# A change to a kernel

A Trainium2 kernel in raw Bass. Each change is traced through the code before it is run; then its result is given, and at the end why.

## The inputs

From the reference program:

~~~python
kernel_name = 'mk_decoder_preln_d4_seqx_r8_30cd80'
~~~

The reference program's inputs, by name, type and shape:

~~~text
x: float32 [8, 128, 256]
ctx_2048: float32 [8, 128, 256]
mask_BxS2_if1: int32 [8, 128]
mask_BxS2_bk0: bool [8, 128]
L0_attn_Wu: float32 [256, 256]
L0_attn_bu: float32 [256]
L0_attn_Wv: float32 [256, 256]
L0_attn_bv: float32 [256]
L0_attn_Wg1: float32 [64, 256]
L0_attn_bg1: float32 [64]
L0_attn_Wg2: float32 [256, 64]
L0_attn_bg2: float32 [256]
L0_attn_conv_w: float32 [256, 1, 3]
L0_attn_conv_b: float32 [256]
L0_xattn_w: float32 [256]
L0_xattn_u: float32 [256]
L0_ffn_router_w: float32 [32, 256]
L0_ffn_gate_w: float32 [32, 96, 256]
L0_ffn_up_w: float32 [32, 96, 256]
L0_ffn_down_w: float32 [32, 256, 96]
L1_attn_Wq: float32 [256, 256]
L1_attn_Wk: float32 [256, 64]
L1_attn_Wv: float32 [256, 64]
L1_attn_Wo: float32 [256, 256]
L1_xattn_wq: float32 [256, 2048]
L1_xattn_wk: float32 [256, 512]
L1_xattn_wv: float32 [256, 512]
L1_xattn_wo: float32 [2048, 256]
L1_xattn_wk_ctx: float32 [256, 512]
L1_xattn_wv_ctx: float32 [256, 512]
L1_xattn_q_norm_w: float32 [128]
L1_xattn_k_norm_w: float32 [128]
L1_ffn_gate_w: float32 [256, 8]
L1_ffn_gate_b: float32 [8]
L1_ffn_expert_w: float32 [8, 256, 256]
L1_ffn_expert_b: float32 [8, 256]
L2_attn_W_in: float32 [256, 1288]
L2_attn_conv_w: float32 [768, 4]
L2_attn_conv_b: float32 [768]
L2_attn_dt_bias: float32 [8]
L2_attn_A_log: float32 [8]
L2_attn_D_param: float32 [8]
L2_attn_norm_w: float32 [512]
L2_attn_W_out: float32 [512, 256]
L2_xattn_w_q: float32 [256, 256]
L2_xattn_w_k: float32 [64, 256]
L2_xattn_w_v: float32 [64, 256]
L2_xattn_w_o: float32 [256, 256]
L2_xattn_b_o: float32 [256]
L2_ffn_w_gate: float32 [1024, 256]
L2_ffn_w_up: float32 [1024, 256]
L2_ffn_w_down: float32 [256, 1024]
L3_attn_in_proj_w: float32 [2112, 256]
L3_attn_conv1d_weight: float32 [1536, 1, 4]
L3_attn_conv1d_bias: float32 [1536]
L3_attn_z_bias: float32 [512]
L3_attn_D: float32 [64]
L3_attn_out_proj_w: float32 [256, 512]
L3_ffn_Wr: float32 [16, 256]
L3_ffn_br: float32 [16]
L3_ffn_W1: float32 [1024, 256]
L3_ffn_W2: float32 [256, 1024]
~~~

## The kernel

This version passes the check below. Parts that the changes do not touch are left out, as marked.

~~~python
from contextlib import ExitStack
import numpy as np
import concourse.bass as bass
from concourse import mybir
P = 128
NB = 8
D = 256
N = NB * P
G = 512
BANKS = 8
NEG = -1e30
LOW, IMM = -3.0e38, -3.3e38
ALU = mybir.AluOpType
ACT = mybir.ActivationFunctionType
AX = mybir.AxisListType
# ... lines 16 to 35 left out
UNITS = NB * 8
ROUNDS = -(-UNITS // 3)
# ... lines 38 to 44 left out
QUANT_AT = (54, 57, 60, 63)
SUMS_AT = 7
ARENA_A = 5632
ARENA_B = 12288
V_WINDOWS = sum(W_L1A.values())
# ... lines 50 to 141 left out
def heads_plan(sums_at=None):
    l = []
    for r in range(ROUNDS + 5):
# ... lines 145 to 150 stand in the diff
            l += [("qt", 0)]
        l += [("o", bp) for bp in range(4) if (16 * bp + 15) // 3 + 4 == r]
# ... lines 153 to 160 left out
def round_of(r):
    return range(3 * r, min(3 * r + 3, UNITS)) if r >= 0 else ()
# ... lines 163 to 178 left out
def banks(plan):
    job_of, bank_of, use_of, uses, turn = {}, [], [], [0] * BANKS, 0
    for layer, keys in plan.items():
        kept = []
        for key in keys:
# ... lines 184 to 192 left out
def build(nc, a, out):
    plan = plans()
    job_of, bank_of, use_of = banks(plan)
    with ExitStack() as ctx:
        def sb(name, cols, dt=F32):
            return ctx.enter_context(nc.sbuf_tensor(name, [P, cols], dt))
        def sem(name):
            return ctx.enter_context(nc.semaphore(name))
        cst_at, ncst = offsets(CST)
        vec_at, nvec = offsets(VEC)
        cst_t, vec_t = sb("cst", ncst), sb("vec", nvec)
        X = sb("X", NB * D)
        XN = sb("XN", NB * D)
        XT = sb("XT", 2 * N)
        C = sb("C", NB * D)
        CT = sb("CT", 2 * N)
        WA, WB = sb("WA", ARENA_A), sb("WB", ARENA_B)
# ... lines 210 to 214 left out
        def cst(name, p0=0, p1=P):
            return cst_t[p0:p1, slice(*cst_at[name])]
# ... lines 217 to 225 left out
        bank_free = [sem(f"bank_free{i}") for i in range(BANKS)]
        cst_in, x_in, ctx_in = sem("cst_in"), [sem(f"x_in{g}") for g in range(2)], sem("ctx_in")
        ident_in, vec_in, pick_ready = sem("ident_in"), sem("vec_in"), sem("pick_ready")
        windows_zero = sem("windows_zero")
# ... lines 230 to 235 left out
        parked = [sem(f"parked{i}") for i in range(3)]
# ... lines 237 to 249 left out
        act_to_dve, dve_to_act = Handoff("act_to_dve"), Handoff("dve_to_act")
        dve_to_pool, pool_to_dve, pool_own = Handoff("dve_to_pool"), Handoff("pool_to_dve"), sem("pool_own")
# ... lines 252 to 257 stand in the diff
        weight_sums, weight_scales, weights_ready = sem("weight_sums"), sem("weight_scales"), sem("weights_ready")
        gate_squares, gate_roots = Handoff("gate_squares"), Handoff("gate_roots")
        squares_to_pool, rms_to_dve = Handoff("squares_to_pool"), Handoff("rms_to_dve")
# ... lines 261 to 265 left out
        def stepper(name):
            own, latest = Handoff(name), []
            def step(to=own):
                if isinstance(to, int):
                    latest[:] = [bank_free[bank_of[to]], use_of[to] + 1]
# ... lines 271 to 275 left out
        dve_step, dve_last = stepper("dve_own")
        act_step, act_last = stepper("act_own")
        def bank(j, rows=P, cols=G):
            return PS[0:rows, bank_of[j] * G:bank_of[j] * G + cols]
        def full(j):
            return bank_full[bank_of[j]], use_of[j] + 1
        def freed(j):
            return bank_free[bank_of[j]], use_of[j] + 1
        block = ctx.enter_context(nc.Block())
        MAGIC = float(3 << 22)
        def r3(ap, b):
            return ap.rearrange("p (a b) -> p a b", b=b)
        def xt(c, lo, hi, T=None):
            return (T or XT)[:, c * N + lo:c * N + hi]
        sm = lambda lo, n: small[:, lo:lo + n]
        head_power = sm(832, 16)
        def W(arena, sizes, name, lo=0, hi=None, p1=P, base=0):
# ... lines 293 to 295 left out
        def wk(lo, n, p0=0, p1=P):
            return work[p0:p1, lo:lo + n]
        def wkb(lo, n, p0=0, p1=P):
# ... lines 299 to 304 left out
        parts, parts_t, pick = wkb(16384, NB * 96), wkb(16896, N, 0, 96), wkb(17408, 1024, 0, 96)
        def l0f_w(q):
            return wk(8192 + (q % 2) * N, N)
        def l0f_h(m):
# ... lines 309 to 315 stand in the diff
            return wk(6144, 2048) if i == 3 else WB[:, 4128 + i * 2048:4128 + (i + 1) * 2048]
        ctx_w = wk(15360, 2048)
        def ctx_keys(b):
            return WA[:, (b % 2) * G:(b % 2 + 1) * G]
        def ctx_out(n):
            return WA[:, 1024 + (n % 3) * G:1024 + (n % 3 + 1) * G]
# ... lines 322 to 327 left out
        def l0x_tiles(c):
            return tuple(wk(4096 + (4 * c + i) * N, N) for i in range(4))
# ... lines 330 to 333 left out
            return wk(10240 + (u % 8) * G, G)
        def l3a_rate(i):
# ... lines 336 to 341 stand in the diff
            return wk(9216 + (2 * c + g) * G, G)
        def l3a_xa(i):
            return C[0:64, i * G:(i + 1) * G]
# ... lines 345 to 355 left out
        def l2f_normed(g):
            return C[:, 0:1024] if g == 0 else XN[:, 1024:2048]
        def l2f_whole(g):
            return C[:, 1024:1536].bitcast(BF16) if g == 0 else wkb(8704, 1024)
        def l2f_xt(g):
            return C[:, 1536:2048].bitcast(BF16) if g == 0 else wkb(9216, 1024)
# ... lines 362 to 384 left out
        def _(sp):
# ... lines 386 to 389 left out
            sp.dma_start(r3(X[:, 0:N], D), a["x"][0:4].rearrange("b t d -> t b d")).then_inc(x_in[0], 16)
            sp.dma_start(cst("ident"), a["cst"][:, slice(*cst_at["ident"])]).then_inc(ident_in, 16)
            sp.dma_start(r3(X[:, N:2 * N], D), a["x"][4:8].rearrange("b t d -> t b d")).then_inc(x_in[1], 16)
            load(WA, "l0a", wa_in)
            sp.dma_start(vec_t[:, :], a["vec"]).then_inc(vec_in, 16)
            sp.dma_start(r3(C[:, :], D), a["ctx"].rearrange("b t d -> t b d")).then_inc(ctx_in, 16)
# ... lines 396 to 420 left out
            sp.wait_ge(*full(last("l1a")))
# ... lines 422 to 430 left out
            load(WA, "l1f", wa_in)
# ... lines 432 to 436 left out
            for layer, free_by, arena, s in (("l2x", "l1f", WA, wa_in), ("l2f", "l2a", WB, wb_in),
                                             ("l3a", "l2x", WA, wa_in), ("l3f", "l2f", WB, wb_in)):
# ... lines 439 to 441 left out
            sp.dma_start(r3(C[:, :], D), a["ctx"].rearrange("b t d -> t b d")).then_inc(ctx_in, 16)
            for bp in range(4):
                sp.wait_ge(x_final, bp + 1)
                sp.dma_start(out[2 * bp:2 * bp + 2].rearrange("b t d -> t b d"), r3(X[:, bp * G:(bp + 1) * G], D)).then_inc(y_out, 16)
# ... lines 446 to 452 stand in the diff
            nc.gpsimd.memset(head_power, -0.5).then_inc(pool_own, 1)
            pool.wait_ge(pool_own, 2)
# ... lines 455 to 466 left out
            for part in range(3):
                lo = 32 * part
                if part:
# ... lines 470 to 476 stand in the diff
            pool.wait_ge(tables_ready, 2)
            for c in range(2):
                one = cst("ident", 0, 64)[:, 32 * c:32 * c + 32].rearrange("p (a d) -> p a d", d=8)
# ... lines 480 to 489 left out
            for q in range(QUADS):
                pool.wait_ge(exp_in[q % QUAD_SLOTS], 80 * (q // QUAD_SLOTS + 1))
                if q >= 2:
                    pool.wait_ge(*full(job_of["l0f", "up", 3 * q - 4, 1]))
# ... lines 494 to 496 left out
            for k, n in enumerate(("k", "ks")):
                for c in range(2):
# ... lines 499 to 504 stand in the diff
                t = r3(pool_rot, P)
                bc = lambda ap, lo, n: ap[lo:lo + n, :].unsqueeze(1).to_broadcast([n, 4, P])
# ... lines 507 to 518 left out
            for w in range(8):
# ... lines 520 to 528 left out
                if w == 0:
                    pool.sem_inc(turned.sem, turned.give())
# ... lines 531 to 535 left out
                pool_steps[0] += 1
                pool.wait_ge(pool_own, pool_steps[0])
                nc.gpsimd.tensor_tensor(sm(640 + lo, 16), sm(768 + lo, 16), head_power, ALU.pow).then_inc(head_roots.sem, head_roots.give())
# ... lines 539 to 545 stand in the diff
            nc.gpsimd.tensor_copy(tri_halves[64:128, :], cst("tri", 64, 128)[:, 64:128]).then_inc(halves_ready, 1)
            pool.wait_ge(halves_ready, 2)
            for b in range(NB):
                pool.wait_ge(gate_squares.sem, gate_squares.next())
                nc.gpsimd.tensor_scalar(sm(144 + b, 1), sm(144 + b, 1), 1.0 / 512, 1e-5, ALU.mult, ALU.add).then_inc(pool_own, 1)
                pool_steps[0] += 1
# ... lines 552 to 557 stand in the diff
                w = W(WB, W_L2F, n)
                for step in range(3):
                    if done:
                        pool.wait_ge(weights_ready, done)
                    if step == 0:
                        ins = nc.gpsimd.tensor_scalar(w, w, sm(139 + i, 1), MAGIC, ALU.mult, ALU.add)
                    elif step == 1:
                        ins = nc.gpsimd.tensor_scalar(w, w, MAGIC - 1.0, MAGIC + 1.0, ALU.max, ALU.min)
                    else:
# ... lines 567 to 577 stand in the diff
                nc.gpsimd.tensor_tensor(rstd, t, sm(112, 4), ALU.pow).then_inc(pool_to_dve.sem, pool_to_dve.give())
                pool.wait_ge(pool_to_dve.sem, pool_to_dve.given)
                next_step(nc.gpsimd.tensor_tensor(t, var, rstd, ALU.mult))
# ... lines 581 to 623 left out
            pool.wait_ge(*full(job_of["l3a", "ln", 1, 1]))
# ... lines 625 to 628 left out
            for i in range(4):
                nc.gpsimd.memset(l3a_x(i), 0.0).then_inc(windows_zero, 1)
            for g in range(2):
                if g:
                    pool.wait_ge(*full(job_of["l3a", "yb", 0, 7]))
                for i in range(4):
                    lo = 14336 + (4 * g + i) * 64
                    nc.gpsimd.tensor_copy(r3(wk(10240 + i * G, G), 8), wk(lo, 64).unsqueeze(2).to_broadcast([P, 64, 8])).then_inc(rates_ready, 1)
                for u in range(32):
                    n = 32 * g + u
                    if n >= 4:
                        pool.wait_ge(*full(job_of["l3a", "seg", (n - 4) // 32, (n - 4) % 32]))
                    steps = dt_exchanged[:, n * 8:n * 8 + 8] if n % 2 else wk(14336 + n * 8, 8)
                    nc.gpsimd.tensor_tensor(r3(l3a_step(n), 64), steps.unsqueeze(2).to_broadcast([P, 8, 64]),
                                            tri_halves.unsqueeze(1).to_broadcast([P, 8, 64]), ALU.mult).then_inc(half_steps.sem, half_steps.give())
# ... lines 644 to 646 left out
        def _(pe):
            latest = [0]
            def begin(*key):
                j = latest[0] = job_of[key]
                if use_of[j]:
                    pe.wait_ge(bank_free[bank_of[j]], use_of[j])
                return bank(j)
            def end(ins, *key):
                ins.then_inc(bank_full[bank_of[job_of[key] if key else latest[0]]], 1)
# ... lines 656 to 701 left out
            def heads(layer, wo, pad):
                kbd = r3(wk(0, 8 * N), N)
                for key in heads_plan(SUMS_AT if layer == "l2x" else None):
# ... lines 705 to 712 left out
                    if key[0] == "s":
                        if key[1] % 3:
                            continue
                        units = round_of(key[1] // 3)
                        if layer == "l1a" and UNITS // 2 in units:
# ... lines 718 to 720 left out
                        for u, o in zip(units, os):
# ... lines 722 to 724 left out
                            else:
                                mm(r3(o, P), identb[:, :], pad[:, b * P:(b + 1) * P].unsqueeze(1).to_broadcast([P, 4, P]), True, False)
                        for u, o in zip(units, os):
                            r, b, c = 32 * (u % 4), u // 8, u // 4 % 2
                            end(mm(r3(o, P), XN[r:r + 32, c * N + b * P:c * N + (b + 1) * P],
# ... lines 730 to 732 left out
                    if key[0] == "t":
                        pe.wait_ge(*freed(J(layer, "s", key[1])))
                        for i in range(4):
                            ins = nc.tensor.transpose(o[:, i * P:(i + 1) * P],
                                                      wk(12288 + (key[1] % 8) * G + i * P, P), cst("ident"))
# ... lines 738 to 757 stand in the diff
                                ins = mm(o[:, i * D:(i + 1) * D], XT[:, lo:lo + P],
                                         wo[:, c * D:(c + 1) * D], c == 0, c == 1)
# ... lines 760 to 768 left out
            w = lambda n, *k, **kw: W(WA, W_L0A, n, *k, **kw)
# ... lines 770 to 773 left out
            for rc in range(2):
                if rc == 1:
                    pe.wait_ge(ctx_in, 16)
                    transposes("l0a", "ctx", C, False)
# ... lines 778 to 813 left out
                        ins = nc.tensor.transpose(o[:, kv * P:(kv + 1) * P], ctx_keys(x)[:, kv * P:(kv + 1) * P], cst("ident"))
# ... lines 815 to 832 left out
            for m in range(CHUNKS + 1):
                if m < CHUNKS:
                    q, part = m // 3, m % 3
# ... lines 836 to 900 left out
            for t in range(-4, 35):
# ... lines 902 to 961 left out
                if 3 <= t:
                    x = t - 3
                    o = begin("l1x", "o", x)
                    pe.wait_ge(*freed(J("l1x", "pv", x)))
# ... lines 966 to 974 left out
                        ins = nc.tensor.transpose(o[:, b * P:(b + 1) * P], head_sums[:, b * P:(b + 1) * P], cst("ident"))
# ... lines 976 to 1020 left out
                    ins = nc.tensor.transpose(o[:, cc * P:(cc + 1) * P], wk(cc * N + b * P, P), cst("ident"))
# ... lines 1022 to 1035 left out
                        ins = nc.tensor.transpose(o[:, cc * P:(cc + 1) * P], wk(10240 + x * G + cc * P, P), cst("ident"))
# ... lines 1037 to 1133 left out
                        ins = nc.tensor.transpose(o[:, cc * P:(cc + 1) * P], wk(cc * G + i * P, P), cst("ident"))
# ... lines 1135 to 1207 left out
                    ins = nc.tensor.transpose(o[:, i * P:(i + 1) * P], wk(g * G + i * P, P), cst("ident"))
# ... lines 1209 to 1251 left out
        def _(act):
            J = lambda *k: job_of[k]
            f = nc.scalar.activation
            def evac(layer, tag, T, cs, halves=(0, 1)):
                for g in halves:
                    for c in cs:
                        j = J(layer, tag, g, c)
                        act.wait_ge(*full(j))
                        f(xt(c, g * G, (g + 1) * G, T), bank(j), ACT.Copy).then_inc(*act_step(j))
            def evac_logits(layer, tag):
                j = J(layer, tag)
                act.wait_ge(*full(j))
                f(logits(layer), bank(j)[:, 0:256], ACT.Copy).then_inc(*act_step(j))
# ... lines 1265 to 1279 left out
            for rc in range(2):
                if rc == 1:
                    evac("l0a", "ctx", CT, (0, 1))
                for g in range(2):
                    j = J("l0a", "gate", rc, g)
                    act.wait_ge(*full(j))
                    f(wk(1024 + rc * N + g * G, G), bank(j), ACT.Sigmoid, bias=vec("bg2", rc)).then_inc(*act_step(act_to_dve))
                    act.wait_ge(*act_last())
                    act.sem_inc(bank_free[bank_of[j]], 1)
# ... lines 1289 to 1298 left out
            def evict_to(j, scale=None):
# ... lines 1300 to 1304 left out
                if scale is None:
                    f(ctx_out(n), bank(j), ACT.Copy).then_inc(*act_step(j))
                else:
                    f(ctx_out(n), bank(j), ACT.Copy, scale=scale).then_inc(*act_step(j))
                act.wait_ge(*act_last())
                act.sem_inc(to_park.sem, to_park.give())
            for b in range(NB + 2):
# ... lines 1312 to 1319 left out
                if 1 <= b <= NB:
# ... lines 1321 to 1326 left out
                    act.wait_ge(*act_last())
                    act.sem_inc(bank_free[bank_of[j]], 1)
# ... lines 1329 to 1334 left out
            for m in range(CHUNKS):
# ... lines 1336 to 1341 left out
                if m == 0:
                    j = J("l0f", "wt")
                    act.wait_ge(*full(j))
                    f(parts_t, bank(j, 96).bitcast(BF16), ACT.Copy).then_inc(*act_step(j))
                for q in range(QUADS):
                    if m == max(0, 3 * q - 1):
                        for g in range(2):
# ... lines 1349 to 1352 left out
                            f(l0f_w(q)[:, g * G:(g + 1) * G], bank(j), ACT.Copy).then_inc(*act_step(j))
            def values(layer):
# ... lines 1355 to 1362 stand in the diff
            def block_keys(layer, c, g, src, *to):
                for i in range(4):
                    f(wk((4 * c + i) * N + g * G, G), src, ACT.Copy, scale=cst("blk")[:, i:i + 1]).then_inc(*act_step(*(to if i == 3 else ())))
            def input_norm(g):
                act.wait_ge(input_roots.sem, input_roots.next())
                for i in range(4):
                    b = 4 * g + i
                    f(l2f_normed(g)[:, i * D:(i + 1) * D], X[:, b * D:(b + 1) * D], ACT.Identity,
# ... lines 1371 to 1374 left out
            def quantised_evac(layer, g):
                j = J(layer, "qt", g)
                act.wait_ge(*full(j))
                f(l2f_xt(g), bank(j).bitcast(BF16), ACT.Copy).then_inc(*act_step(j))
            def heads(layer):
                for key in heads_plan(SUMS_AT if layer == "l2x" else None):
                    if key[0] == "ws":
                        continue
                    if key[0] == "qt":
                        quantised_evac("l2x", 0)
                        continue
                    if layer == "l2x" and key[0] == "s" and key[1] == QUANT_AT[0]:
                        input_norm(0)
                    if layer == "l2x" and key[0] == "s" and key[1] == QUANT_AT[3]:
                        input_whole(0)
                    u, j = key[1], J(layer, *key)
                    if layer == "l2x" and key[0] == "s" and key[1] in (3, 9, 15):
# ... lines 1392 to 1395 left out
                        f(WB[:, 9216:9216 + 2048], W(WB, W_L2F, ("gate", "up", "down")[i]), ACT.Abs, accum_out=sm(128 + i, 1)).then_inc(weight_sums, 1)
                    if key[0] == "s":
# ... lines 1398 to 1403 stand in the diff
                    elif key[0] == "t" and u % 2 == 0:
                        act.wait_ge(*full(j))
                        if u >= 8:
                            act.wait_ge(*full(J(layer, "pv", (u - 8) // 4)))
                        f(wk(8192 + (u % 8) * G, G), bank(j), ACT.Copy).then_inc(*act_step(j))
            def queries_to_sbuf(g):
                for c in range(2):
                    j = J("l1a", "q", c, g)
                    act.wait_ge(*full(j))
                    f(l1a_q(c, g), bank(j), ACT.Copy).then_inc(*act_step(queries_out))
            def spread_keys(g):
                for c in range(2):
                    j = J("l1a", "kr", c, g)
                    act.wait_ge(*full(j))
                    block_keys("l1a", c, g, bank(j), j)
            normalise(0)
            evac("l1a", "ln", XT, (0,), (0,))
            normalise(1)
            queries_to_sbuf(0)
            evac("l1a", "ln", XT, (0,), (1,))
# ... lines 1424 to 1427 left out
            act.wait_ge(*act_last())
            act.sem_inc(act_to_pe.sem, act_to_pe.give())
            heads("l1a")
            ln("l1x")
            for t in range(-4, 34):
                w, r = t // 4 + 1, t % 4
                if 0 <= t < 32:
                    for s_ in range(2):
# ... lines 1436 to 1444 left out
                        act.wait_ge(*act_last())
                        act.sem_inc(bank_free[bank_of[j]], 1)
                if w < 8:
                    if r == 0:
# ... lines 1449 to 1454 left out
                        f(l1x_k(w, 1), r3(bank(j), P), ACT.Copy).then_inc(*act_step())
                        f(l1x_sq(0), bank(j), ACT.Square).then_inc(*act_step(act_to_dve if turned_by_dve(w, "k") else to_turn))
                        act.wait_ge(*act_last())
                        act.sem_inc(bank_free[bank_of[j]], 1)
                    if r == sums_of_keys_at(w):
# ... lines 1460 to 1462 left out
                        act.wait_ge(*act_last())
                        act.sem_inc(bank_free[bank_of[j]], 1)
                    for hh in queries_at(w, r):
# ... lines 1466 to 1469 left out
                        f(l1x_q(w, hh), bank(j), ACT.Copy).then_inc(*act_step())
                        f(l1x_sq(1 + hh), bank(j), ACT.Square).then_inc(*act_step(act_to_dve if turned_by_dve(w, hh) else to_turn))
                        act.wait_ge(*act_last())
                        act.sem_inc(bank_free[bank_of[j]], 1)
                    if r == 2:
                        j = J("l1x", "rq", w)
                        act.wait_ge(*full(j))
                        f(head_sums, bank(j), ACT.Copy).then_inc(*act_step(j))
                    for i in values_at(w, r):
                        j = J("l1x", "v", w // 4, i)
                        act.wait_ge(*full(j))
                        f(l1x_v(w // 4, i, 1), bank(j), ACT.Copy).then_inc(*act_step(j))
                if 0 <= t < 32:
                    act.wait_ge(sums_inverse.sem, sums_inverse.next())
                    for q in range(4):
                        pq = l1x_p(t)[:, q * D:(q + 1) * D]
                        f(pq, pq, ACT.Copy, scale=sm(704 + (t % 4) * 16 + 12 + q, 1)).then_inc(*act_step(*([scaled_probs] if q == 3 else [])))
                if 2 <= t:
# ... lines 1488 to 1492 left out
                    f(C[:, (x % 3) * G:(x % 3 + 1) * G], bank(j), ACT.Copy).then_inc(*act_step(j))
                if w < 8 and r == 2:
                    j = J("l1x", "rt", w)
                    act.wait_ge(*full(j))
                    f(r3(sm(768 + (w % 4) * 16, 16), 4), bank(j).rearrange("p (b h k) -> p b h k", h=4, k=32)[:, :, :, 0], ACT.Copy).then_inc(*act_step(head_squares))
                    act.wait_ge(*act_last())
                    act.sem_inc(bank_free[bank_of[j]], 1)
# ... lines 1500 to 1515 left out
            def softplus(lo, n, rates=None):
                act.wait_ge(dve_to_act.sem, dve_to_act.next())
                f(wk(lo + n, n), wk(lo, n), ACT.Abs).then_inc(*act_step())
                act.wait_ge(*act_last())
                f(wk(lo + n, n), wk(lo + n, n), ACT.Exp, scale=-1.0).then_inc(*act_step())
                act.wait_ge(*act_last())
# ... lines 1522 to 1543 left out
            for b in range(NB):
                j = J("l2a", "x", b)
                act.wait_ge(*full(j))
                f(wk(6144 + b * G, G), bank(j), ACT.Copy).then_inc(*act_step(j))
            for b in range(NB + 3):
# ... lines 1549 to 1554 left out
                if b >= 3:
                    x = b - 3
                    act.wait_ge(dve_to_act.sem, dve_to_act.next())
                    act.wait_ge(*act_last())
# ... lines 1559 to 1563 left out
                    f(l2a_yt(x), bank(j), ACT.Copy).then_inc(*act_step(j))
            ln("l2x")
            for c in range(2):
                for g in range(2):
                    j = J("l2x", "q", c, g)
                    act.wait_ge(*full(j))
                    f(XN[:, c * N + g * G:c * N + (g + 1) * G], bank(j), ACT.Copy, scale=float(8 ** -0.5)).then_inc(*act_step(j))
# ... lines 1571 to 1574 left out
            act.sem_inc(act_to_pe.sem, act_to_pe.give())
# ... lines 1576 to 1597 left out
            def hidden_evac(b):
# ... lines 1599 to 1602 left out
                f(XT[:, :].bitcast(BF16)[:, (b % 4) * 1024:(b % 4 + 1) * 1024], bank(j).bitcast(BF16), ACT.Copy).then_inc(*act_step(j))
# ... lines 1604 to 1626 left out
            act.wait_ge(*act_last())
# ... lines 1628 to 1635 left out
            for g in range(2):
# ... lines 1637 to 1654 left out
                if g == 0:
                    act.wait_ge(windows_zero, 6)
                for i in range(4):
                    j = J("l3a", "x", 4 * g + i)
                    act.wait_ge(dve_to_act.sem, dve_to_act.next())
                    for c in range(4):
                        f(l3a_x(i).rearrange("p (a c w) -> p a c w", c=4, w=32)[:, :, c, c * 8:c * 8 + 8],
                          bank(j).rearrange("p (a c w) -> p a c w", c=4, w=8)[:, :, c, :], ACT.Copy).then_inc(*act_step(*([j] if c == 3 else [])))
                for u in range(32):
                    if u % 8 == 0:
                        i = u // 8
                        for par in range(2):
# ... lines 1667 to 1670 left out
                            f(r3(l3a_cbo(i, par), 64), r3(bank(j, 64), P)[:, :, 64:P], ACT.Copy).then_inc(*act_step(act_to_dve))
# ... lines 1672 to 1701 left out
        def _(dve):
            v = nc.vector
            J = lambda *k: job_of[k]
            def stats(*blocks):
                dve.wait_ge(*dve_last())
                for b in blocks:
                    v.bn_stats(sm(b * 6, 6), X[:, b * D:(b + 1) * D]).then_inc(*dve_step())
# ... lines 1709 to 1748 left out
            v.tensor_copy(identb[:, :], cst("ident")).then_inc(*dve_step())
            def masks_and_ones():
                v.tensor_copy(onesb[:, :], cst("ones")).then_inc(*dve_step())
# ... lines 1752 to 1756 left out
                v.tensor_reduce(valid[:, :], r3(m8, P), AX.X, ALU.max).then_inc(*dve_step())
# ... lines 1758 to 1777 left out
            for rc in range(2):
                for g in range(2):
# ... lines 1780 to 1792 left out
                    v.tensor_tensor(wk(5120 + rc * N + g * G, G), cs, vg, ALU.mult).then_inc(*dve_step(*fin))
# ... lines 1794 to 1807 left out
            for c in range(2):
                kp, _, _, _ = l0x_tiles(c)
                v.scalar_tensor_tensor(b3(kp), sm(160, P).unsqueeze(1).to_broadcast([P, NB, P]), sm(132 + c, 1),
                                       b3(xt(c, 0, N)), ALU.mult, ALU.add).then_inc(*dve_step(dve_to_act))
# ... lines 1812 to 1815 left out
            for c in range(2):
# ... lines 1817 to 1834 left out
                v.reciprocal(e, e).then_inc(*dve_step())
# ... lines 1836 to 1853 left out
            def softmax_top(j, n, k, wt, bias=None):
                lg, e_ = wk(4096, NB * n), wk(4096, NB * n)
                dve.wait_ge(*full(j))
                v.tensor_reduce(sm(96, NB), r3(bank(j, P, NB * n), n), AX.X, ALU.max).then_inc(*dve_step())
                dve.wait_ge(*dve_last())
                v.tensor_tensor(r3(lg, n), r3(bank(j, P, NB * n), n),
                                sm(96, NB).unsqueeze(2).to_broadcast([P, NB, n]), ALU.subtract).then_inc(*dve_step(dve_to_act))
                dve.wait_ge(*dve_last())
                dve.sem_inc(bank_free[bank_of[j]], 1)
# ... lines 1863 to 1879 left out
            v.tensor_reduce(sm(104, NB), r3(wt, NE), AX.X, ALU.add).then_inc(*dve_step())
            dve.wait_ge(*dve_last())
            v.reciprocal(sm(104, NB), sm(104, NB)).then_inc(*dve_step())
            dve.wait_ge(*dve_last())
            v.tensor_tensor(r3(wt, NE), r3(wt, NE), sm(104, NB).unsqueeze(2).to_broadcast([P, NB, NE]), ALU.mult).then_inc(*dve_step())
# ... lines 1885 to 1887 left out
            for part in range(1, 3):
                rest = wk(5632, NB * NE)
                v.tensor_tensor(r3(rest, NE), r3(wt if part == 1 else rest, NE), r3(parts, 96)[:, :, 32 * part - 32:32 * part], ALU.subtract).then_inc(*dve_step())
                dve.wait_ge(*dve_last())
                v.tensor_copy(r3(parts, 96)[:, :, 32 * part:32 * part + 32], r3(rest, NE)).then_inc(*dve_step(*([dve_to_pe] if part == 2 else [])))
                dve.wait_ge(*dve_last())
            for m in range(CHUNKS):
# ... lines 1895 to 1910 left out
                if m % 3 == 2 and q + 2 < QUADS:
                    dve.wait_ge(*dve_last())
                    dve.sem_inc(dve_to_act.sem, dve_to_act.give())
# ... lines 1914 to 1923 left out
            def activation_scales(g):
# ... lines 1925 to 1931 left out
                v.reciprocal(sm(168 + lo, 4), sm(160 + lo, 4)).then_inc(*dve_step())
# ... lines 1933 to 1936 left out
            def quantise_input(g, step):
# ... lines 1938 to 1945 left out
                if step == 1:
                    if g == 0:
                        dve.wait_ge(input_normed.sem, input_normed.next())
                    v.tensor_reduce(sm(160 + 4 * g, 4), r3(normed, D), AX.X, ALU.max, apply_absolute_value=True).then_inc(*dve_step())
# ... lines 1950 to 1957 left out
            def products(b):
                for h in range(2):
                    dve.wait_ge(act_to_dve.sem, act_to_dve.next())
                    dve.sem_inc(bank_free[bank_of[J("l2f", "gate", b, h)]], 1)
# ... lines 1962 to 1965 left out
            def maxima(b):
                for h in range(2):
                    dve.wait_ge(*freed(J("l2f", "up", b, h)))
                v.tensor_reduce(sm(160 + b, 1), wk(b * 1024, 1024), AX.X, ALU.max, apply_absolute_value=True).then_inc(*dve_step())
            def hidden_factors(g):
                activation_scales(g)
                dve.wait_ge(*dve_last())
                dve.sem_inc(hidden_scales.sem, hidden_scales.give())
                dequant(g, 200, 2)
                dve.wait_ge(*dve_last())
            def hidden_evac(b):
                j = J("l2f", "ht", b)
                dve.wait_ge(*full(j))
# ... lines 1979 to 1984 stand in the diff
                        continue
                    if key[0] == "s":
                        u = key[1]
                        if layer == "l2x" and u in QUANT_AT:
                            quantise_input(0, QUANT_AT.index(u))
# ... lines 1990 to 1993 left out
                        v.tensor_reduce(sm(704 + (u % 8) * 4, 4), r3(bank(j), P), AX.X, ALU.max, negate=True).then_inc(*dve_step(dve_to_act))
                    elif key[0] == "t":
# ... lines 1996 to 2000 left out
                        if u >= 8:
                            dve.wait_ge(*full(J(layer, "pv", (u - 8) // 4)))
                        v.tensor_copy(wk(8192 + (u % 8) * G, G), bank(j)).then_inc(*dve_step(j))
                    elif key[0] == "pv":
# ... lines 2005 to 2018 stand in the diff
                        v.tensor_scalar(sm(136, 3), bank(j, P, 3), 1.0 / (D * 1024), 1e-5, ALU.mult, ALU.max).then_inc(*dve_step(j))
                        dve.wait_ge(*dve_last())
                        v.reciprocal(sm(139, 3), sm(136, 3)).then_inc(weight_scales, 1)
                    elif key[0] == "o":
                        j = J(layer, "o", key[1])
                        dve.wait_ge(*full(j))
                        x2 = X[:, key[1] * G:(key[1] + 1) * G]
# ... lines 2026 to 2028 left out
            evac_half("l1a", 0)
            normalise_half(1)
            tb = lambda ap: ap.unsqueeze(1).to_broadcast([P, 4, P])
            for g in range(2):
                t = wk(12288, G)
                j = J("l1a", "k", g)
                dve.wait_ge(*full(j))
                v.tensor_tensor(r3(l1a_k(g), P), r3(bank(j, 64), P), cst("cos1", 0, 64).unsqueeze(1).to_broadcast([64, 4, P]), ALU.mult).then_inc(*dve_step())
                v.tensor_tensor(r3(t[0:64, :], P), r3(bank(j)[64:128, :], P), cst("sin1", 64, 128).unsqueeze(1).to_broadcast([64, 4, P]), ALU.mult).then_inc(*dve_step(j))
# ... lines 2038 to 2084 left out
            def root(w):
                dve.wait_ge(key_normed.sem, key_normed.next())
                v.reciprocal(l1x_root, l1x_root).then_inc(*dve_step(*([key_rooted] if w else [])))
            for t in range(-3, 36):
# ... lines 2089 to 2099 left out
                if 0 <= t < 32:
                    for s_ in range(2):
                        j = J("l1x", "s", t, s_)
                        dve.wait_ge(*full(j))
                        v.tensor_reduce(sm(base + 2 * s_, 2), r3(bank(j), D), AX.X, ALU.max).then_inc(*dve_step())
# ... lines 2105 to 2111 left out
                if 0 <= t < 32:
                    dve.wait_ge(act_to_dve.sem, act_to_dve.next())
                    dve.wait_ge(act_to_dve.sem, act_to_dve.next())
                    v.reciprocal(sm(base + 12, 4), sm(base + 8, 4)).then_inc(*dve_step(sums_inverse))
                if 1 <= t < 33:
                    x = t - 1
                    for kc in range(2):
                        j = J("l1x", "t", x, kc)
                        dve.wait_ge(*full(j))
                        if x >= 2:
                            dve.wait_ge(*full(J("l1x", "pv", x - 2)))
# ... lines 2123 to 2133 left out
            v.tensor_tensor(r3(vals, width)[:, :, 0:8], r3(bank(j, P, 256), 32)[:, :, 0:8],
                            vec("gate_b").unsqueeze(1).to_broadcast([P, NB, 8]), ALU.add).then_inc(*dve_step(j))
# ... lines 2136 to 2140 left out
            for n in range(32 + 2):
                if n < 32:
# ... lines 2143 to 2145 left out
                    v.tensor_tensor(r3(wk((n % 4) * G, G), D), r3(bank(j), D),
                                    expert_b[:, e * D:(e + 1) * D].unsqueeze(1).to_broadcast([P, 2, D]), ALU.add).then_inc(*dve_step(dve_to_act))
                    dve.wait_ge(*dve_last())
                    dve.sem_inc(bank_free[bank_of[j]], 1)
# ... lines 2150 to 2168 left out
            def conv(j, dst, taps):
# ... lines 2170 to 2176 left out
                dve.sem_inc(bank_free[bank_of[j]], 1)
# ... lines 2178 to 2181 left out
            for g in range(2):
                for cc in range(6):
                    if (g, cc) == (1, 2):
                        j = J("l2a", "rt")
                        dve.wait_ge(*full(j))
                        v.tensor_tensor(r3(raw, 8), r3(bank(j, P, 256), 32)[:, :, 24:32], vec("dt_bias").unsqueeze(1).to_broadcast([P, NB, 8]), ALU.add).then_inc(*dve_step(j))
                        dve.wait_ge(*dve_last())
                        dve.sem_inc(dve_to_act.sem, dve_to_act.give())
# ... lines 2190 to 2199 left out
            v.scalar_tensor_tensor(r3(am, 8), r3(dt, 8), -1.0, sm(128, 8).unsqueeze(1).to_broadcast([P, NB, 8]), ALU.mult, ALU.mult).then_inc(*dve_step())
            dve.wait_ge(*dve_last())
            for b in range(NB + 5):
                if b < NB:
                    if b >= 2:
                        dve.wait_ge(*full(J("l2a", "seg", b - 2, 1)))
                    v.tensor_tensor(r3(XN[:, (b % 2) * 1024:(b % 2 + 1) * 1024], P), b8(am[:, b * 8:(b + 1) * 8], P),
                                    cst("tri").unsqueeze(1).to_broadcast([P, 8, P]), ALU.mult).then_inc(*dve_step(decay_steps))
                if 1 <= b <= NB:
# ... lines 2209 to 2222 left out
                    v.tensor_tensor(r3(e_, P), r3(e_, P), cbm.unsqueeze(1).to_broadcast([P, 8, P]), ALU.mult).then_inc(*dve_step(decayed_scores))
                    v.tensor_tensor(r3(xs, 64), r3(xs, 64), b8(vec("D2"), 64), ALU.mult).then_inc(*dve_step())
                if 2 <= b < NB + 2:
# ... lines 2226 to 2234 left out
                    dve.sem_inc(dve_to_act.sem, dve_to_act.give())
# ... lines 2236 to 2241 left out
            v.tensor_tensor(r3(X[:, :], D), r3(X[:, :], D), vec("b_o").unsqueeze(1).to_broadcast([P, NB, D]), ALU.add).then_inc(*dve_step())
# ... lines 2243 to 2285 left out
            dve.sem_inc(bank_free[bank_of[j]], 1)
# ... lines 2287 to 2415 left out
            v.tensor_copy(r3(wkb(8768, 1024, 0, 16), 64), cst("ident", 0, 16)[:, 0:16].unsqueeze(2).to_broadcast([16, 16, 64])).then_inc(*dve_step())
# ... lines 2417 to 2511 left out
~~~

## The check

Each version is built for the chip and then run in the instruction-level simulator with its race detector on. The run must end, and the outputs must be finite and agree with the reference within bounds. A version can fail by a data race, a semaphore race, a deadlock, NaN or inf, wrong values, a read of memory that it has not written, or a refusal by the build. The simulator fills memory that was never written with NaN and refuses most reads of bytes that still belong to an earlier tile.

## Change 1, to the kernel above

~~~diff
--- before.py
+++ after.py
@@ -145,6 +145,7 @@
         l += [("s", u) for u in round_of(r)]
         if r == sums_at:
             l += [("ws",)]
+        l += [("rb", x) for x in (UNITS // 4 - 1,) if (4 * x + 3) // 3 + 3 == r]
         l += [("pv", x) for x in range(UNITS // 4) if (4 * x + 3) // 3 + 2 == r]
         l += [("t", u) for u in round_of(r - 1)]
         if sums_at is not None and r == ROUNDS + 1:
@@ -252,6 +253,7 @@
         tables_ready, queries_out = sem("tables_ready"), Handoff("queries_out")
         halves_ready, steps_ready, rates_ready = sem("halves_ready"), sem("steps_ready"), sem("rates_ready")
         half_steps, turned, head_squares, head_roots = Handoff("half_steps"), Handoff("turned"), Handoff("head_squares"), Handoff("head_roots")
+        folded_once, folded_twice, inverse_sums = sem("folded_once"), sem("folded_twice"), sem("inverse_sums")
         sums_inverse, scaled_probs = Handoff("sums_inverse"), Handoff("scaled_probs")
         to_turn, key_normed, key_rooted = Handoff("to_turn"), Handoff("key_normed"), Handoff("key_rooted")
         key_squares, key_roots, scaled_keys, to_park = Handoff("key_squares"), Handoff("key_roots"), Handoff("scaled_keys"), Handoff("to_park")
@@ -309,7 +311,7 @@
             return wk((m % 2) * N, N)
         def l0f_s(m):
             return wk(2048 + (m % 2) * N, N)
-        v_windows, ones_window = WA[:, V_WINDOWS:V_WINDOWS + 2072], WA[:, V_WINDOWS + 2072:V_WINDOWS + 2128]
+        v_windows = WA[:, V_WINDOWS:V_WINDOWS + 2072]
         masks = WA[:, V_WINDOWS + 2128:V_WINDOWS + 2128 + N // 2].bitcast(BF16)
         wq = WB[:, 6144:9216].bitcast(BF16)
         def l3a_x(i):
@@ -336,6 +338,21 @@
             return wk(10240 + i * G, G, 64, 128)
         exchange, spread = WA[:, 4816:4944], [WA[0:64, 4944 + c * P:4944 + (c + 1) * P] for c in range(2)]
         keys_beside = WA[:, 5200:5456]
+        def fold_once(layer, u, n=1):
+            if layer == "l1a":
+                return C[:, (u % 2) * D:(u % 2 + 1) * D]
+            lo = u % 4 * D
+            return XT[:, N + lo:N + lo + n * D] if u % 8 < 4 else WA[:, 1664 + lo:1664 + lo + n * D]
+        def fold_twice(u, n=1):
+            return C[:, 512 + (u % 8) * P:512 + (u % 8 + n) * P]
+        def inverse_job(layer, x):
+            return job_of[(layer, "pv", x + 1) if x + 1 < UNITS // 4 else (layer, "rb", x)]
+        def folded(layer, u):
+            return folded_once, (UNITS if layer == "l2x" else 0) + u + 1
+        def inverted(layer, x):
+            return inverse_sums, (UNITS // 4 if layer == "l2x" else 0) + x + 1
+        def inverse_spread(x):
+            return wk(17920 + (x % 2) * P, P)
         def l1a_k(g):
             return wk(8192 + g * G, G, 0, 64)
         def l1a_q(c, g):
@@ -446,7 +463,6 @@
             sp.wait_ge(y_out, 64)
         @block.gpsimd
         def _(pool):
-            both = WA[:, V_WINDOWS:V_WINDOWS + 2072 + 56]
             pool_steps = [1]
             nc.gpsimd.memset(sm(112, 4), -0.5).then_inc(pool_own, 1)
             pool.wait_ge(pool_own, 1)
@@ -470,7 +486,7 @@
                     pool.wait_ge(pick_ready, part)
                 nc.gpsimd.tensor_copy(r3(pick[lo:lo + 32, :], 32), cst("ident", lo, lo + 32)[:, lo:lo + 32].unsqueeze(2).to_broadcast([32, 32, 32])).then_inc(pick_ready, 1)
             pool.wait_ge(pick_ready, 3)
-            nc.gpsimd.memset(both, 0.0).then_inc(windows_zero, 1)
+            nc.gpsimd.memset(v_windows, 0.0).then_inc(windows_zero, 1)
             pairs = cst("ident").rearrange("p (a b) -> p a b", b=2)
             for k in range(2):
                 nc.gpsimd.tensor_copy(r3(exchange, 2)[:, :, k], pairs[:, :, 1 - k]).then_inc(tables_ready, 1)
@@ -499,6 +515,15 @@
                     nc.gpsimd.tensor_copy(r3(keys_beside[:, c * P + k * 64:c * P + k * 64 + 64], 8),
                                           W(WA, W_L1A, n, c * D, (c + 1) * D).rearrange("p (a r d) -> p a r d", r=4, d=8)[:, :, 0, :]).then_inc(tables_ready, 1)
             roots()
+            for u in range(UNITS):
+                halves = r3(wk(12288 + (u % 8) * G, G), P)
+                pool.wait_ge(*freed(job_of[("l1a", "s", u)]))
+                nc.gpsimd.tensor_tensor(r3(fold_once("l1a", u), 64), halves[:, :, 0:64], halves[:, :, 64:P], ALU.add).then_inc(folded_once, 1)
+                pool.wait_ge(folded_once, u + 1)
+                if u >= 8:
+                    pool.wait_ge(inverse_sums, (u - 8) // 4 + 1)
+                once = r3(fold_once("l1a", u), 64)
+                nc.gpsimd.tensor_tensor(r3(fold_twice(u), 32), once[:, :, 0:32], once[:, :, 32:64], ALU.add).then_inc(folded_twice, 1)
             roots()
             def turn(q, cos, sin):
                 h = lambda ap, lo: ap[lo:lo + 64]
@@ -539,7 +564,7 @@
             roots()
             roots()
             pool.wait_ge(*full(job_of["l2a", "z", NB - 1]))
-            nc.gpsimd.memset(both, 0.0).then_inc(windows_zero, 1)
+            nc.gpsimd.memset(v_windows, 0.0).then_inc(windows_zero, 1)
             pool.wait_ge(windows_zero, 2)
             nc.gpsimd.tensor_copy(tri_halves[0:64, :], cst("tri", 0, 64)[:, 0:64]).then_inc(halves_ready, 1)
             pool.wait_ge(halves_ready, 1)
@@ -552,6 +577,14 @@
                 pool.wait_ge(pool_own, pool_steps[0])
                 nc.gpsimd.tensor_tensor(sm(152 + b, 1), sm(144 + b, 1), sm(112, 1), ALU.pow).then_inc(gate_roots.sem, gate_roots.give())
             roots()
+            def folds(*rounds):
+                for u in (u for r in rounds for u in round_of(r)):
+                    halves = r3(wk(12288 + (u % 8) * G, G), P)
+                    pool.wait_ge(*freed(job_of["l2x", "s", u]))
+                    if u >= 8:
+                        pool.wait_ge(*inverted("l2x", (u - 8) // 4))
+                    nc.gpsimd.tensor_tensor(r3(fold_once("l2x", u), 64), halves[:, :, 0:64], halves[:, :, 64:P], ALU.add).then_inc(folded_once, 1)
+            folds(*range(SUMS_AT + 1))
             pool.wait_ge(weight_scales, 1)
             done = 0
             for i, n in enumerate(("gate", "up", "down")):
@@ -567,11 +600,13 @@
                         ins = nc.gpsimd.tensor_scalar(wq[:, i * 2048:(i + 1) * 2048], w, MAGIC, None, ALU.subtract)
                     ins.then_inc(weights_ready, 1)
                     done += 1
+                    folds(SUMS_AT + done)
             def next_step(ins):
                 ins.then_inc(pool_own, 1)
                 pool_steps[0] += 1
                 pool.wait_ge(pool_own, pool_steps[0])
             for g in range(2):
+                folds(*(range(SUMS_AT + 10, QUANT_AT[0] // 3) if g == 0 else range(QUANT_AT[0] // 3, ROUNDS)))
                 pool.wait_ge(dve_to_pool.sem, dve_to_pool.next())
                 var, rstd, t = r3(sm(64 + 8 * g, 8), 2)[:, :, 1], sm(88 + 4 * g, 4), sm(116 + 4 * g, 4)
                 next_step(nc.gpsimd.tensor_scalar(t, var, 1e-5, None, ALU.add))
@@ -738,20 +773,24 @@
                         end(ins)
                     elif key[0] == "pv":
                         x = key[1]
+                        if x:
+                            pe.wait_ge(*inverted(layer, x - 1))
+                            nc.tensor.transpose(o[:, P:2 * P], inverse_spread(x - 1), cst("ident"))
                         pe.wait_ge(*freed(J(layer, "t", 4 * x + 2)))
                         pe.wait_ge(*freed(J(layer, "t", 4 * x + 3)))
-                        for part in range(2):
-                            for h in range(4):
-                                for k in range(4):
-                                    u = 4 * x + k
-                                    window = v_windows[:, u * 32 + 24 - 8 * h:u * 32 + 56 - 8 * h] if part == 0 else ones_window[:, 24 - 8 * h:56 - 8 * h]
-                                    ins = mm(o[32 * k:32 * k + 32, part * P:(part + 1) * P], window,
-                                             wk(8192 + (u % 8) * G + h * P, P), h == 0, h == 3)
+                        for h in range(4):
+                            for k in range(4):
+                                u = 4 * x + k
+                                ins = mm(o[32 * k:32 * k + 32, 0:P], v_windows[:, u * 32 + 24 - 8 * h:u * 32 + 56 - 8 * h],
+                                         wk(8192 + (u % 8) * G + h * P, P), h == 0, h == 3)
                         end(ins)
+                    elif key[0] == "rb":
+                        pe.wait_ge(*inverted(layer, key[1]))
+                        end(nc.tensor.transpose(o[:, P:2 * P], inverse_spread(key[1]), cst("ident")))
                     else:
                         bp = key[1]
                         for x in range(4):
-                            pe.wait_ge(*freed(J(layer, "pv", 4 * bp + x)))
+                            pe.wait_ge(*freed(inverse_job(layer, 4 * bp + x)))
                         for i in range(2):
                             for c in range(2):
                                 lo = (bp % 2) * G + (2 * i + c) * P
@@ -1355,8 +1394,6 @@
                 j = J(layer, "v")
                 act.wait_ge(windows_zero, 1 if layer == "l1a" else 2)
                 act.wait_ge(*full(j))
-                f(ones_window[:, 24:32], cst("ones")[:, 0:8], ACT.Copy).then_inc(*act_step())
-                act.wait_ge(*act_last())
                 f(r3(v_windows[:, 24:24 + 2048], 32)[:, :, 0:8], r3(bank(j), 8), ACT.Copy).then_inc(*act_step(act_to_pe))
                 act.wait_ge(*act_last())
                 act.sem_inc(bank_free[bank_of[j]], 1)
@@ -1398,6 +1435,7 @@
                         act.wait_ge(dve_to_act.sem, dve_to_act.next())
                         if u >= 8:
                             act.wait_ge(*full(J(layer, "t", u - 8)))
+                            act.wait_ge(*folded(layer, u - 8))
                         for h in range(4):
                             f(wk(12288 + (u % 8) * G + h * P, P), bank(j)[:, h * P:(h + 1) * P], ACT.Exp,
                               bias=sm(704 + (u % 8) * 4 + h, 1)).then_inc(*act_step(*([j] if h == 3 else [])))
@@ -1979,6 +2017,24 @@
                 if b >= 4:
                     dve.wait_ge(*full(J("l2f", "o", b - 4)))
                 v.tensor_copy(XT[:, :].bitcast(BF16)[:, (b % 4) * 1024:(b % 4 + 1) * 1024], bank(j).bitcast(BF16)).then_inc(*dve_step(j))
+            def inverse_of(layer, x):
+                sums, inverse = wk(18176, 16), wk(18192, 16)
+                if layer == "l1a":
+                    dve.wait_ge(folded_twice, 4 * x + 4)
+                    v.tensor_reduce(sums, r3(fold_twice(4 * x, 4), 32), AX.X, ALU.add).then_inc(*dve_step())
+                else:
+                    dve.wait_ge(*folded(layer, 4 * x + 3))
+                    v.tensor_reduce(sums, r3(fold_once(layer, 4 * x, 4), 64), AX.X, ALU.add).then_inc(*dve_step())
+                dve.wait_ge(*dve_last())
+                v.reciprocal(inverse, sums).then_inc(*dve_step())
+                dve.wait_ge(*dve_last())
+                if x >= 2:
+                    dve.wait_ge(*full(J(layer, "pv", x - 1)))
+                v.tensor_copy(r3(inverse_spread(x), 8), inverse.unsqueeze(2).to_broadcast([P, 16, 8])).then_inc(inverse_sums, 1)
+            def scaled_outputs(x, j):
+                lo = (x // 4 % 2) * G + (x % 4) * P
+                dve.wait_ge(*dve_last())
+                v.tensor_tensor(XT[:, lo:lo + P], XT[:, lo:lo + P], bank(j, P, 2 * P)[:, P:2 * P], ALU.mult).then_inc(*dve_step(j))
             def heads(layer):
                 for key in heads_plan(SUMS_AT if layer == "l2x" else None):
                     if key[0] == "qt":
@@ -2005,14 +2061,20 @@
                         x = key[1]
                         bp, lo = x // 4, (x // 4 % 2) * G + (x % 4) * P
                         j = J(layer, "pv", x)
+                        inverse_of(layer, x)
                         dve.wait_ge(*full(j))
-                        rs = wk(17920, P)
-                        v.reciprocal(rs, bank(j)[:, P:2 * P]).then_inc(*dve_step())
-                        dve.wait_ge(*dve_last())
                         if bp >= 2:
                             dve.wait_ge(*full(J(layer, "o", bp - 2)))
-                        v.tensor_tensor(XT[:, lo:lo + P], bank(j, P, P), rs, ALU.mult).then_inc(*dve_step(j))
-                        dve.wait_ge(*dve_last())
+                        v.tensor_copy(XT[:, lo:lo + P], bank(j, P, P)).then_inc(*dve_step())
+                        if x:
+                            scaled_outputs(x - 1, j)
+                        else:
+                            dve.wait_ge(*dve_last())
+                            dve.sem_inc(bank_free[bank_of[j]], 1)
+                    elif key[0] == "rb":
+                        j = J(layer, "rb", key[1])
+                        dve.wait_ge(*full(j))
+                        scaled_outputs(key[1], j)
                     elif key[0] == "ws":
                         j = J(layer, "ws")
                         dve.wait_ge(*full(j))
~~~

### Trace

1. The hunks, in order.
- `heads_plan`: adds key `("rb", 15)`, placed before `pv`.
- Semaphores: three new ones, `folded_once`, `folded_twice`, `inverse_sums`.
- Views: `ones_window` is dropped. New views `fold_once` (C, or XT and WA), `fold_twice` (C), `inverse_spread` (work 17920 to 18176), plus job and wait helpers.
- Pool: memsets cover `v_windows` only; fold loops run in l1a and l2x, the latter cut up between weight steps.
- PE: `pv` gains a transpose, loses the ones matmuls; `rb` is a transpose alone; `o` waits on `inverse_job`.
- ACT: no ones write; `exp` waits on `folded`.
- DVE: `inverse_of`, `scaled_outputs`, new `pv` and `rb` branches; scratch at work 18176 to 18208.

2. Plan numbers. UNITS = 64, ROUNDS = 22, rounds run 0 to 26. `rb`: (4*15+3)//3+3 = 24. `pv` x=0 is round 3, x=4 is 8, x=8 is 13, x=12 is 19, x=15 is 23. `o` falls in rounds 9, 14, 19, 25. Does `o` always follow its `inverse_job`? `o` 0 needs pv 4 (8), `o` 1 needs pv 8 (13), `o` 2 needs pv 12, the same round 19 but listed earlier, and `o` 3 needs `rb` (24). All precede. ACT meets `rb` and falls through both branches. `plans()` and PE's `begin` for the key are left out.

3. Does the transposed inverse match the output rows? V for unit u sits at 24+32u; the window starts at 32u+24-8h, so V lands in rows 32k+8h+d. The spread has column 8*(4k+h)+d, because the sums run over u then head and each is repeated 8 times. After the transpose that is row 32k+8h+d against query. The values match, and the sum of exp over keys equals the old ones product.

4. PSUM in `pv`. The transpose writes columns 128 to 256 of the bank, then sixteen matmuls write 0 to 128 with `h == 0` starting each quadrant's group. The Trainium skill's PSUM page says `first_mm` clears bits over bank and quadrant, not data, so the transposed inverses survive. Four groups are open at once, but each owns a quadrant (32k), which the same page calls independent. Matmuls complete in program order, so the one increment in `end(ins)` covers the transpose. DVE reads one PSUM input and one SBUF input in `scaled_outputs`, which is legal; for x=0 columns 128 to 256 are neither written nor read.

5. `inverse_spread`, slot x%2. Could DVE overwrite x-2 while PE still reads it? Its reader is the transpose in pv x-1, and `dve.wait_ge(*full(J(layer, "pv", x - 1)))` stands before the copy. PE's read of x-1 waits `inverted(layer, x - 1)`. Thresholds: l1a 1 to 16, l2x 17 to 32, one increment each. RAW between reduce, reciprocal and copy is held by two `dve_last` waits. Rewriting `inverse` in the next call comes after several later DVE steps that were waited for.

6. XT outputs. The copy for x and the multiply for x-1 are separated by `dve.wait_ge(*dve_last())`, so pv x-1's copy is finished too. The multiply increments the bank of pv x, and `o` waits on that job. In-order DVE means the freed bank also covers the copy. At x=8 (bp 2) the copy waits for `o` 0; the multiply there is for x=7, in the other half. For x=0 the bank is freed by one `sem_inc`, so each job gives one increment.

7. l1a folds. `fold_once` slot u%2: u+2 overwrites what the second fold of u reads. Between them the pool waits for `folded_once` u+2, from the instruction issued after that read; each Pool core also stays in its own partitions. `fold_twice` slot u%8: reuse waits `inverse_sums` (u-8)//4+1, the reduce that reads it. For u=8 that is 1, and u=63 needs 14. Reduce shape: 4*128 = 512 columns, 16 groups of 32. The exp tile in work 12288+ is kept until read by ACT's `folded(layer, u - 8)`.

8. l1a cycle question. DVE at pv x waits for `folded_twice` 4x+4; fold 4x+3 needs inverse x-2, done earlier. It also needs exp 4x+3, whose maximum DVE made two rounds before, and exp 4x+3 needs fold 4x-5, again older. PE's pv x needs inverse x-1, made at DVE's earlier `pv` key without needing pv x. No loop appears. Pool sits between two `roots()` calls: the l2x folds also follow one `roots()`, consistent with one call per norm, the second here being l1x. The body of `roots` is left out.

9. l2x folds. `folds(*range(8))` gives u 0 to 23; nine weight steps give rounds 8 to 16; g=0 gives round 17; g=1 gives 18 to 21. All 22 rounds appear once, in order, so `folded_once` 65 to 128 matches `folded`. Could Pool block at `weight_scales`? Fold 23 needs inverse 3, made at DVE's pv 3 in round 7, just after `ws` of round 7. DVE's `ws` needs only PE's matmul and ACT's sums from u 3, 9, 15. Before g=0's `dve_to_pool`, folds reach u=53, needing inverse 11 (round 17), while DVE starts the quantisation at u=54, round 18. ACT at u=54 waits for roots that Pool can then give. g=1 signals only after the first half's quantisation, and the printed heads loop calls only `quantise_input(0, ...)`.

10. l2x fold places. u%8 below 4 uses XT 1024 to 2048; `o` and the outputs use only 0 to 1024. The projections that read XT come before the scores: the fold waits for ACT's exp, which follows `values`. u%8 from 4 to 7 uses WA 1664 to 2688. Does that touch `v_windows` at V_WINDOWS? The sizes in `W_L1A` and the l2x weights are left out. If V_WINDOWS is 2688, the old windows end at 2688+2128 = 4816, exactly where `exchange` starts, and the fold region ends exactly at the windows. A sum of 2176 would instead put the masks' end at 4816 and make folds 6 and 7 land on the windows. The printed lines do not decide; the exact fit of 1664+1024 favours 2688. The reduce takes 1024 columns, 16 groups of 64. Slot reuse waits `inverted((u - 8) // 4)`, its reader. The l3a load into WA waits for l2x to end, after `rb`, hence after every fold.

11. C in l1a. Columns 0 to 1536 are written by Pool. C held the context for l0; its PE transposes are long drained by the chain to the first exp. l1x writes C only after l1a's outputs, which rest on all folds. l2x keeps off C, where `l2f_normed(0)` lives.

12. Removed waits and bounds. `windows_zero` still counts 1, 2, then 6. The heads' scratch in work now ends at 18208 against the old 18048; the size of work is left out. Pool operands are SBUF only.

13. Weighing. No ordering fault is found in printed lines. Remaining doubt: the WA fold region against hidden weight sizes, and the width of work. The riskiest new access is Pool's `fold_once` for l2x in WA; its reuse is closed by `pool.wait_ge(*inverted("l2x", (u - 8) // 4))`. The forecast is that the check passes.

Verdict before the run: it passes the check (chance of passing: 77 in 100).

### Result

The version passed the check. It also gave the right result on a Trainium2 chip.

## Why change 1 passed

A near version deadlocked:

~~~text
DeadlockException: Deadlock detected!
simulate(): machine quiescent with 28 timeline(s) still parked — deadlock:
  core 0 I-11722: parked on SemWait { wait: SyncWait { sync_type: semaphore, id: 185, ant_name: Some("input_roots"), wait_mode: sem_ge_imm, wait_value: Some(1), wait_reg: None }, receive_overhead_ns: 8 }
  core 0 I-1209: parked on SemWait { wait: SyncWait { sync_type: semaphore, id: 108, ant_name: Some("bank_free0"), wait_mode: sem_ge_imm, wait_value: Some(96), wait_reg: None }, receive_overhead_ns: 8 }
[cut]
~~~

From that version to this one:

~~~diff
--- before.py
+++ after.py
@@ -607,5 +607,5 @@
                 pool.wait_ge(pool_own, pool_steps[0])
             for g in range(2):
-                folds(*(range(SUMS_AT + 10, SUMS_AT + 12) if g == 0 else range(SUMS_AT + 12, ROUNDS)))
+                folds(*(range(SUMS_AT + 10, QUANT_AT[0] // 3) if g == 0 else range(QUANT_AT[0] // 3, ROUNDS)))
                 pool.wait_ge(dve_to_pool.sem, dve_to_pool.next())
                 var, rstd, t = r3(sm(64 + 8 * g, 8), 2)[:, :, 1], sm(88 + 4 * g, 4), sm(116 + 4 * g, 4)
~~~

The place that could most easily have broken is Pool's order of l2x folds against the first `input_roots`.

Pool runs its instructions in program order. Before g = 0 gives its roots (the line that gives `input_roots` is left out), it runs `folds(*(range(SUMS_AT + 10, QUANT_AT[0] // 3) ...))`, which is `range(17, 18)`: round 17, u = 51 to 53.

ACT calls `input_norm(0)` at score key u = 54, ahead of that unit's exp. Its first line is `act.wait_ge(input_roots.sem, input_roots.next())`. Each fold waits on `pool.wait_ge(*freed(job_of["l2x", "s", u]))`, and that bank is freed by the same unit's exp. Fold 54 must therefore come after the roots, and `QUANT_AT[0] // 3` = 18 puts it in g = 1.

The near version used `range(17, 19)`, adding round 18, u = 54 to 56, before the roots. ACT then waits for Pool, and Pool waits for ACT. The message counts 28 parked timelines, and its printed lines show two: one wait on `input_roots` at 1, and one on `bank_free0` at 96. They are likely ACT and Pool's fold of a round 18 unit; the message names neither engine nor job.

The rule, from the code: on Pool, no wait on an exp may precede the handoff that ACT awaits before that exp. The chip run also gave the right result.

The trace in hindsight. The forecast was right. Step 9 decided it: "folds reach u=53" before g = 0, while ACT at u = 54 "waits for roots that Pool can then give". Recounted, 54 // 3 = 18 and `range(17, 18)` holds only round 17, units 51 to 53.

Step 10 rested on left-out sizes (`W_L1A`) and step 12 on the hidden width of the work buffer; the pass shows no harm from either, though it does not print V_WINDOWS. Steps 8 and 9 lean on the unprinted body of `roots` and on where g = 1 signals; the pass settles that these do not deadlock.

To carry over. When a change slots per-unit work on one engine among its handoffs to another, and that work waits on the other engine's step for the same unit (here the exp), find the unit at which the other engine waits for each handoff ahead of that step, and check that the work placed before the handoff stops at the unit before it.
